# A change to a kernel

A Trainium2 kernel in Tile. Each change is traced through the code before it is run; then its result is given, and at the end why.

## The kernel

This version passes the check below. Parts that the changes do not touch are left out, as marked.

~~~python
# ... lines 1 to 3 stand in the diff
from concourse import mybir
F32 = mybir.dt.float32
F16 = mybir.dt.float16
BF16 = mybir.dt.bfloat16
I32 = mybir.dt.int32
U16 = mybir.dt.uint16
U8 = mybir.dt.uint8
AF = mybir.ActivationFunctionType
ALU = mybir.AluOpType
AX = mybir.AxisListType
PSUM = bass.MemoryType.PSUM
DRAM = bass.MemoryType.DRAM
P = 128
N = 1024
NT = N // P
C = 64
NB = 64
S = N // NB
GC = 8
NG = C // GC
NP = GC // 2
MAGIC = 12582912.0
NEVER = 4000.0
# ... lines 27 to 33 stand in the diff
    in_block = (r >= 0) & (r < 32) & (r // S == k % 2)
    parts = {
        "ident": (k == m),
        "noteye": (k != m),
        "onehot": (k == m) * 1.0 - (k == m + 2),
        "below": (k // S == m // S) & (k % S < m % S),
        "spread": in_block,
        "spread_lo": in_block & (r % S < 8),
        "spread_hi": in_block & (r % S >= 8),
        "gather": (m - 56 == k // 32 + 4 * (k // S % 2)),
        "bucket": np.broadcast_to(np.repeat(np.arange(NB), GC)[None, :], (P, NB * GC)),
        "place": np.broadcast_to(np.arange(N)[None, :], (P, N)),
        "parity": (k % 2 == np.arange(2)[None, :]),
        "bit": 2.0 ** (k % 8),
    }
    at, cols = {}, 0
    for name, a in parts.items():
# ... lines 51 to 60 stand in the diff
            return cp.tile(shape, dtype, name=name)
        c16 = {}
        with tc.tile_pool(name="setup", bufs=1) as sp, \
                tc.tile_pool(name="setup_ps", bufs=1, space=PSUM) as spp:
            tab = sp.tile([P, table.shape[1]], F32, name="tab")
            nc.sync.dma_start(tab, table)
            def part(name):
                a, n = at[name]
                return tab[:, a:a + n]
            for name in ("ident", "noteye", "onehot", "below", "spread", "spread_lo", "spread_hi",
                         "bucket", "place"):
                c16[name] = fixed("c_" + name, [P, at[name][1]], F16)
                nc.vector.tensor_copy(c16[name], part(name))
            ident = fixed("ident32", [P, P], F32)
            nc.vector.tensor_copy(ident, part("ident"))
            gather = fixed("gather32", [P, P], F32)
            nc.vector.tensor_copy(gather, part("gather"))
            parity = fixed("parity", [P, 2], F32)
            nc.vector.tensor_copy(parity, part("parity"))
            bit = fixed("bit", [P, 1], U16)
            nc.vector.tensor_copy(bit, part("bit"))
# ... lines 82 to 93 left out
            w0 = sp.tile([C, C], F32, name="w0")
            nc.sync.dma_start(w0, W0)
            w0t_ps = spp.tile([C, C], F32, name="w0t_ps")
# ... lines 97 to 115 left out
            whi = sp.tile([96, 2, P], F32, name="whi")
            nc.sync.dma_start(whi[:, :, 0:C], Whh.rearrange("(a p) h -> p a h", p=96))
            nc.sync.dma_start(whi[:, :, C:P], Wih.rearrange("(a p) h -> p a h", p=96))
            whi_ps = spp.tile([P, 2, 96], F32, name="whi_ps")
# ... lines 120 to 127 left out
            bi = sp.tile([1, 3 * C], F32, name="bi")
            nc.sync.dma_start(bi, bih[None, :])
            bh = sp.tile([1, 3 * C], F32, name="bh")
# ... lines 131 to 135 left out
            m1 = fixed("m1", [C, P], F32)
            nc.sync.dma_start(m1, M1)
            mb1c = fixed("mb1c", [P, 1], F32)
            nc.sync.dma_start(mb1c, mb1[:, None])
            m2 = fixed("m2", [P, C], F32)
            nc.sync.dma_start(m2, M2)
            mb2r = fixed("mb2r", [1, C], F32)
            nc.sync.dma_start(mb2r, mb2[None, :])
        lt = [fixed(f"lt{i}", [P, 3, 5 * P], BF16) for i in range(2)]
        for t in lt:
            nc.vector.memset(t, 0.0)
        with tc.For_i(0, B, 2) as b:
            with tc.tile_pool(name="pair", bufs=1) as gp:
                VT = [gp.tile([P, NT, N], F16, name=f"VT{g}") for g in range(2)]
                mB = [gp.tile([P, N], F16, name=f"mB{g}") for g in range(2)]
                X = [gp.tile([P, NT, C], F32, name=f"X{g}") for g in range(2)]
                H = gp.tile([P, NT, 2, C], F32, name="H")
# ... lines 153 to 166 stand in the diff
            tc.tile_pool(name="ga", bufs=3) as pa, \
            tc.tile_pool(name="gps", bufs=1, space=PSUM) as ps, \
            tc.tile_pool(name="gps2", bufs=2, space=PSUM) as ps2:
        mu8 = p1.tile([2 * NT, P], U8, name="mu8")
        nc.sync.dma_start(mu8, nodemask[bass.ds(b, 2), :].rearrange("g (t p) -> (g t) p", p=P))
        mf = p1.tile([2 * NT, P], F32, name="mf")
        nc.vector.tensor_copy(mf, mu8)
        mps = ps.tile([P, 2 * NT], F32, name="mps", tag="nm")
        nc.tensor.transpose(mps, mf, ident[:2 * NT, :2 * NT])
        nc.vector.tensor_copy(maskT, mps)
        aug = p1.tile([C + 1, N], F32, name="aug")
        nc.vector.memset(aug[C:C + 1, :], 1.0)
        def neighbours(g):
            AT = p2.tile([P, NT, N], F32, name="AT")
            CN = p1.tile([P, NT, N], F16, name="CN")
            cnt = p2.tile([P, NT], F32, name="cnt")
            for t in range(NT):
                A = pa.tile([P, N], F32, name="A")
# ... lines 185 to 195 left out
                    tp = ps2.tile([P, 4, P], F32, name="tp")
# ... lines 197 to 200 left out
            skip = p2.tile([P, NT], F32, name="skip")
            nc.vector.tensor_scalar(skip, cnt, 0.5, 0.25, op0=ALU.mult, op1=ALU.add)
            nc.vector.tensor_scalar(skip, skip, MAGIC, MAGIC, op0=ALU.add, op1=ALU.subtract)
            dil = p2.tile([P, NT], F32, name="dil")
# ... lines 205 to 225 left out
                nc.vector.tensor_tensor(d, d, c16["ident"], op=ALU.max)
# ... lines 227 to 233 left out
        def small(name):
            return (p2 if name == "h" else p1).tile([P, NT, C], F32, name=name)
        def norm(g, h):
            st = p2.tile([P, NT], F32, name="st")
            nc.vector.tensor_reduce(st, X[g], axis=AX.X, op=ALU.add)
            nc.vector.tensor_scalar(st, st, 1.0 / C, None, op0=ALU.mult)
            xc = small("xc")
            nc.vector.tensor_sub(xc, X[g], st[:, :, None].to_broadcast([P, NT, C]))
            sq = small("sq")
            nc.vector.tensor_mul(sq, xc, xc)
            va = p2.tile([P, NT], F32, name="va")
            nc.vector.tensor_reduce(va, sq, axis=AX.X, op=ALU.add)
            sd = p2.tile([P, NT], F32, name="sd")
            nc.scalar.activation(sd, va, AF.Sqrt, bias=eps, scale=1.0 / C)
            ri = p2.tile([P, NT], F32, name="ri")
            nc.vector.reciprocal(ri, sd)
            nc.vector.scalar_tensor_tensor(h, xc, 0.0, ri[:, :, None].to_broadcast([P, NT, C]),
                                           op0=ALU.max, op1=ALU.mult)
        def by_feature(AT, h, last=None):
            o = ps2.tile([C, N], F32, name="fm")
            for half in range(2):
                hs = slice(half * 512, (half + 1) * 512)
                for j in range(NT):
                    nc.tensor.matmul(o[:, hs], h[:, j, :], AT[:, j, hs], start=j == 0,
                                     stop=last is None and j == NT - 1)
                if last is not None:
                    for t in range(4 * half, 4 * half + 4):
                        nc.tensor.matmul(o[:, t * P:(t + 1) * P], last[:, t, :], ident, start=False,
                                         stop=t == 4 * half + 3)
            return o
        def by_node(lhsT, w):
            o = ps.tile([P, NT, C], F32, name="nm")
            for t in range(NT):
                nc.tensor.matmul(o[:, t, :], lhsT[:, t * P:(t + 1) * P], w, start=True, stop=True)
            return o
        def layers(g, AT):
# ... lines 270 to 272 left out
            aggT = p1.tile([P, N], F32, name="aggT", tag="cat")
# ... lines 274 to 277 left out
            cat = p1.tile([P, N], F32, name="cat")
            fm = ps2.tile([C, N], F32, name="fm")
# ... lines 280 to 282 left out
            fm = ps2.tile([C, N], F32, name="fm")
# ... lines 284 to 292 left out
                gates = ps2.tile([P, 4, 4 * C], F32, name="gates", tag="fm")
# ... lines 294 to 297 left out
                rz = p2.tile([P, 4, 2 * C], F32, name="rz")
# ... lines 299 to 303 left out
                hn = p2.tile([P, 4, C], F32, name="hn")
# ... lines 305 to 309 left out
            norm(g, h)
            t1 = ps.tile([P, NT, C], F32, name="nm")
            for t in range(NT):
                for j in range(NT):
                    nc.tensor.matmul(t1[:, t, :], AT[:, j, t * P:(t + 1) * P], h[:, j, :],
                                     start=j == 0, stop=j == NT - 1)
            t1s = small("t1s")
            nc.scalar.activation(t1s, t1, AF.Copy, scale=k22)
            rest = small("rest")
            nc.vector.tensor_scalar(rest, h, k02, None, op0=ALU.mult)
            nc.vector.scalar_tensor_tensor(rest, t1, kc[:, 1:2], rest, op0=ALU.mult, op1=ALU.add)
            nc.scalar.activation(aug[0:C, :], by_feature(AT, t1s, rest), AF.Copy)
            nc.vector.tensor_add(X[g], X[g], by_node(aug, wca))
            norm(g, H[:, :, g, :])
        for g in range(2):
            nc.scalar.dma_start(X[g], x[bass.ds(b + g, 1), :, :].rearrange("o (t p) f -> p (o t) f", p=P))
# ... lines 326 to 332 stand in the diff
        for t in range(NT):
            nc.tensor.transpose(hp[:, t * P:(t + 1) * P], H[:, t, :, :].rearrange("p g c -> p (g c)"), ident)
        bufs = [p.tile([P, N], F32, name=f"sv{i}") for i in range(2)]
        nc.scalar.activation(bufs[0], hp, AF.Copy)
        def sides(t, flip, width):
            v = t.rearrange("p (n w) -> p n w", w=width)
            hi = v[:, :, width // 2:]
            return v[:, :, :width // 2], hi[:, :, ::-1] if flip else hi
        steps = [(w == 2 ** k, w) for k in range(1, 11) for w in [2 ** i for i in range(k, 0, -1)]]
        taken = p.tile([P, len(steps), N // 2], F16, name="taken")
        for i, (flip, w) in enumerate(steps):
            a, c = sides(bufs[i % 2], flip, w)
            na, nc_ = sides(bufs[(i + 1) % 2], flip, w)
            tk = taken[:, i, :].rearrange("p (n w) -> p n w", w=w // 2)
            nc.vector.tensor_tensor(na, a, c, op=ALU.min)
            nc.vector.tensor_tensor(nc_, a, c, op=ALU.max)
            nc.vector.tensor_tensor(tk, a, c, op=ALU.is_gt)
        nc.sync.dma_start(sorted_v, bufs[len(steps) % 2])
        place = p.tile([P, N], F16, name="place")
        nc.vector.tensor_copy(place, c16["place"])
        for i, (flip, w) in reversed(list(enumerate(steps))):
            a, c = sides(place, flip, w)
            tk = taken[:, i, :].rearrange("p (n w) -> p n w", w=w // 2)
            dl = p.tile([P, N // 2], F16, name="dl", bufs=2)
            d = dl.rearrange("p (n w) -> p n w", w=w // 2)
            nc.vector.tensor_sub(d, c, a)
            nc.vector.tensor_mul(d, d, tk)
            nc.vector.tensor_add(a, a, d)
            nc.vector.tensor_sub(c, c, d)
        rp = ps.tile([P, N], F16, name="rp")
# ... lines 363 to 369 stand in the diff
            tc.tile_pool(name="qagg", bufs=1, space=PSUM) as pagg, \
            tc.tile_pool(name="qr", bufs=1, space=PSUM) as pr, \
            tc.tile_pool(name="qv", bufs=2, space=PSUM) as pv, \
            tc.tile_pool(name="qa", bufs=3, space=PSUM) as ps:
        kq, coef = [], []
        for n, (tau, wt) in enumerate(zip(TAUS, QWEIGHTS)):
            pos = p1.tile([P, N], F32, name="pos")
            nc.vector.tensor_scalar(pos, mB, tau, -tau, op0=ALU.mult, op1=ALU.add)
            fl = p1.tile([P, N], F32, name="fl")
            nc.vector.tensor_scalar(fl, pos, -0.375, MAGIC, op0=ALU.add, op1=ALU.add)
            lo = p1.tile([P, N], F16, name=f"klo{n}")
            nc.vector.tensor_scalar(lo, fl, MAGIC, None, op0=ALU.subtract)
            nc.vector.tensor_sub(pos, pos, lo)
            hi = p1.tile([P, N], F16, name=f"khi{n}")
            nc.vector.scalar_tensor_tensor(hi, pos, 0.0, lo, op0=ALU.is_gt, op1=ALU.add)
            clo = p1.tile([P, N], F16, name=f"clo{n}")
# ... lines 386 to 391 left out
        sh = [P, NT, C]
        ri = p1.tile(sh, I32, name="ri")
        nc.vector.tensor_copy(ri, rk)
        bki = p1.tile(sh, I32, name="bki")
        nc.vector.tensor_scalar(bki, ri, 4, None, op0=ALU.logical_shift_right)
        nc.vector.tensor_scalar(ri, ri, 15, None, op0=ALU.bitwise_and)
# ... lines 398 to 400 left out
        nc.vector.tensor_scalar(bki, ri, 255, None, op0=ALU.bitwise_and)
        blo = p1.tile(sh, F16, name="blo")
        nc.vector.tensor_copy(blo, bki)
        nc.vector.tensor_scalar(bki, ri, 8, None, op0=ALU.logical_shift_right)
# ... lines 405 to 424 left out
            both = p2.tile([P, NP, 2, S], F32, name="both")
# ... lines 426 to 449 left out
        def buckets(counts, q, half):
# ... lines 451 to 453 left out
            G = p1.tile([P, NP, 512], F16, name="G")
            nc.vector.tensor_tensor(G, cums, k, op=ALU.is_le)
            O = p2.tile([P, NP, 512], F16, name="O")
# ... lines 457 to 501 left out
        for gr in range(NG):
            ws, table = prepare(gr)
            for half in range(2):
                counts = count(ws, half)
                for q in range(6):
                    found = buckets(counts, q, half)
                    if waiting is not None:
                        places(*waiting)
                    waiting = (gr, table, q, half, *found)
        places(*waiting)
        zT = p1.tile([P, N], F32, name="zT", tag="pos")
        nc.vector.tensor_copy(zT[0:C, :], agg)
        h1 = p1.tile([P, N], F32, name="h1", tag="fl")
        for half in range(2):
            hs = slice(half * 512, (half + 1) * 512)
            o = ps.tile([P, 512], F32, name="a")
            nc.tensor.matmul(o, m1, zT[0:C, hs], start=True, stop=True)
            nc.scalar.activation(h1[:, hs], o, AF.Relu, bias=mb1c)
        y = ps.tile([P, NT, C], F32, name="y", tag="a")
        for t in range(NT):
            nc.tensor.matmul(y[:, t, :], h1[:, t * P:(t + 1) * P], m2, start=True, stop=False)
            nc.tensor.matmul(y[:, t, :], ones_row, mb2r, start=False, stop=True)
        ym = p1.tile([P, NT, C], F32, name="ym", tag="bki")
        mk = maskT[:, g * NT:(g + 1) * NT]
# ... lines 526 to 531 stand in the diff
def kernel(**inputs):
# ... lines 533 to 548 stand in the diff
~~~

## The check

Each version is built for the chip and then run in the instruction-level simulator with its race detector on. The run must end, and the outputs must be finite and agree with the reference within bounds. A version can fail by a data race, a semaphore race, a deadlock, NaN or inf, wrong values, a read of memory that it has not written, or a refusal by the build. The simulator fills memory that was never written with NaN and refuses most reads of bytes that still belong to an earlier tile. Tile gives a tile its slot at its first write; tiles of one tag take their slots in the order in which the code first writes them, while other ready work may be reordered; a deadlock over slots is found when the kernel is built. The race detector takes semaphore waits and drains, with what follows from them, as order. Queue order serves between TensorE's matmuls and transposes, except in the row-tile case below; on another engine it does not order a compute instruction's write after an earlier compute instruction's read, whatever the distance. It also counts as data races, when nothing orders them, two engines on one PSUM bank and 32-partition quadrant, reads included; two matmuls from different row tiles of one tiling mode into one bank and quadrant; and two Pool instructions in which different Q7 cores both read or both write the same 16 partitions, the cores being counted from each operand's start partition. A wait on an engine's compute instruction covers its earlier compute instructions. Most reads of SBUF or PSUM bytes last written under another tensor's name are refused, padding included.

## Change 1, to the kernel above

~~~diff
--- before.py
+++ after.py
@@ -1,3 +1,6 @@
+import contextlib
+import functools
+import itertools
 import numpy as np
 import concourse.bass as bass
 import concourse.tile as tile
@@ -27,7 +30,574 @@
 TAUS = (0.25, 0.5, 0.75)
 QWEIGHTS = (0.25, 0.5, 0.25)
 EPS = 1e-5
-def constants():
+GG = 4
+GT = GG * NT
+LIST = 24
+BINS = LIST + 1
+W = LIST + 3
+CLASSES = ((1, 25), (2, 15), (3, 13), (4, 12), (4, 10), (5, 9), (4, 8), (4, 7), (5, 6))
+BIG = 1e30
+def batcher(n):
+    full = 1
+    while full < n:
+        full *= 2
+    layers, p = [], 1
+    while p < full:
+        k = p
+        while k >= 1:
+            layer = [(i + j, i + j + k) for j in range(k % p, full - k, 2 * k) for i in range(k)
+                     if (i + j) // (2 * p) == (i + j + k) // (2 * p) and i + j + k < n]
+            if layer:
+                layers.append(layer)
+            k //= 2
+        p *= 2
+    return layers
+def needed(layers, places):
+    live, kept = set(places), []
+    for layer in reversed(layers):
+        k = [(a, b, a in live, b in live) for a, b in layer if a in live or b in live]
+        for a, b, _, _ in k:
+            live |= {a, b}
+        kept.append(k)
+    return kept[::-1]
+def progressions(s):
+    found, top = [], max(s) + 1
+    for st in sorted(s):
+        found.append((frozenset([st]), (st, 0, 1, 0, 1)))
+        for d in range(1, top):
+            run = [st]
+            while run[-1] + d in s:
+                run.append(run[-1] + d)
+                found.append((frozenset(run), (st, 0, 1, d, len(run))))
+                for e in range(d * (len(run) - 1) + 1, top):
+                    both, k = list(run), 1
+                    while all(x + k * e in s for x in run):
+                        both += [x + k * e for x in run]
+                        k += 1
+                        found.append((frozenset(both), (st, e, k, d, len(run))))
+    return found
+@functools.lru_cache(None)
+def covered(s):
+    s, groups = set(s), []
+    while s:
+        best = max(progressions(s), key=lambda r: (len(r[0]), -r[1][1]))
+        groups.append(best)
+        s -= best[0]
+    return groups
+@functools.lru_cache(None)
+def network(n, places, beam=200):
+    states = {(0,) * n: (0, ())}
+    for layer in needed(batcher(n), range(places)):
+        new = {}
+        for buf, (cost, ops) in states.items():
+            classes = {}
+            for a, b, la, lb in layer:
+                classes.setdefault((buf[a], buf[b], la, lb, b - a), []).append(a)
+            groups = [(*c, sorted(g), ap) for c, s in classes.items() for g, ap in covered(tuple(s))]
+            choices = [("lower", "upper", "both") if la and lb else ("min",) if la else ("max",)
+                       for _, _, la, lb, _, _, _ in groups]
+            if 3 ** sum(len(c) > 1 for c in choices) > 243:
+                choices = [[c[min(i, len(c) - 1)] for c in choices] for i in range(3)]
+            else:
+                choices = itertools.product(*choices)
+            for choice in choices:
+                to, made, paid = list(buf), [], cost
+                for (ba, bb, la, lb, d, g, ap), c in zip(groups, choice):
+                    lo, hi = ("min", ap, d, ba, bb), ("max", ap, d, ba, bb)
+                    if c == "lower":
+                        made += [(*lo, 1 - ba), (*hi, bb)]
+                    elif c == "upper":
+                        made += [(*hi, 1 - bb), (*lo, ba)]
+                    elif c == "both":
+                        made += [(*lo, 1 - ba), (*hi, 1 - bb)]
+                    else:
+                        made += [(*lo, ba)] if c == "min" else [(*hi, bb)]
+                    for x in g:
+                        if c in ("lower", "both"):
+                            to[x] = 1 - ba
+                        if c in ("upper", "both"):
+                            to[x + d] = 1 - bb
+                    paid += (2 if la and lb else 1) * (150 + 256 * len(g))
+                if tuple(to) not in new or new[tuple(to)][0] > paid:
+                    new[tuple(to)] = (paid, ops + tuple(made))
+        states = dict(sorted(new.items(), key=lambda s: s[1][0])[:beam])
+    buf, (_, ops) = min(states.items(), key=lambda s: (s[1][0], sum(s[0])))
+    return ops, buf
+def fast_constants():
+    k, m = np.arange(P)[:, None], np.arange(P)[None, :]
+    r = np.arange(-(NT - 1) * P, N)[None, :]
+    half = {
+        "keys": ((N - r) * (r != k)),
+        "before": (k < m),
+        "bins": np.broadcast_to((BINS - 1 - np.arange(BINS))[None, :], (P, BINS)),
+        "shift": np.broadcast_to(np.repeat(P * np.arange(NT), LIST)[None, :], (P, NT * LIST)),
+        "ordinal": np.broadcast_to(1 + np.arange(LIST)[None, :], (P, LIST)),
+    }
+    kmax = max(n for _, n in CLASSES)
+    cap = [n for tiles, n in CLASSES for _ in range(tiles)]
+    whole = {
+        "ident": (k == m),
+        "selfkey": N - (P * np.arange(NT)[None, :] + k),
+        "rowbase": np.broadcast_to(np.repeat(N * (1 + np.arange(GG)), NT)[None, :], (P, GT)),
+        "place": np.broadcast_to(np.repeat(np.arange(kmax), 5)[None, :], (P, 5 * kmax)),
+        "over": np.broadcast_to((1 + np.arange(LIST)[None, :] >= np.array(cap)[:, None])
+                                .reshape(1, GT * LIST), (P, GT * LIST)),
+    }
+    tables = []
+    for parts, dtype in ((half, np.float16), (whole, np.float32)):
+        at, cols = {}, 0
+        for name, a in parts.items():
+            at[name] = (cols, a.shape[1])
+            cols += a.shape[1]
+        tables += [np.concatenate([a.astype(dtype) for a in parts.values()], axis=1), at]
+    return tables
+class Fast:
+    def __init__(self, tc, half, whole, weights):
+        self.tc, self.nc = tc, tc.nc
+        (W0, W1, b1, W2, b2, Wih, bih, Whh, bhh, Wc, K, bc, M1, mb1, M2, mb2) = weights
+        nc = self.nc
+        self.stack = contextlib.ExitStack()
+        pool = lambda name, bufs, **k: self.stack.enter_context(tc.tile_pool(name=name, bufs=bufs, **k))
+        cp = pool("fconst", 1)
+        def fixed(name, shape, dtype):
+            return cp.tile(shape, dtype, name=name)
+        _, at16, _, at32 = fast_constants()
+        c16 = fixed("c16", [P, half.shape[1]], F16)
+        nc.scalar.dma_start(c16, half)
+        c32 = fixed("c32", [P, whole.shape[1]], F32)
+        nc.scalar.dma_start(c32, whole)
+        for at, c in ((at16, c16), (at32, c32)):
+            for name, (a, n) in at.items():
+                setattr(self, name, c[:, a:a + n])
+        ident = self.ident
+        self.ones16 = fixed("ones16", [P, GT * BINS], F16)
+        nc.vector.memset(self.ones16, 1.0)
+        self.ones_row = fixed("ones_row", [1, P], F32)
+        nc.vector.memset(self.ones_row, 1.0)
+        self.eps = fixed("eps", [P, 1], F32)
+        nc.vector.memset(self.eps, EPS)
+        self.over_sum = fixed("over_sum", [P, 16], F32)
+        nc.vector.memset(self.over_sum, 0.0)
+        with tc.tile_pool(name="fsetup", bufs=1) as sp, \
+                tc.tile_pool(name="fsetup_ps", bufs=1, space=PSUM) as spp:
+            w0 = sp.tile([C, C], F32, name="w0")
+            nc.sync.dma_start(w0, W0)
+            w0t_ps = spp.tile([C, C], F32, name="w0t_ps")
+            nc.tensor.transpose(w0t_ps, w0, ident[:C, :C])
+            self.w0t = fixed("w0t", [C, C], F32)
+            nc.vector.tensor_copy(self.w0t, w0t_ps)
+            self.w1 = fixed("w1", [C, C], F32)
+            nc.sync.dma_start(self.w1, W1)
+            self.b1c = fixed("b1c", [C, 1], F32)
+            nc.sync.dma_start(self.b1c, b1[:, None])
+            self.w2a = fixed("w2a", [C + 1, C], F32)
+            nc.sync.dma_start(self.w2a[:C, :], W2)
+            nc.sync.dma_start(self.w2a[C:C + 1, :], b2[None, :])
+            self.wca = fixed("wca", [C + 1, C], F32)
+            nc.sync.dma_start(self.wca[:C, :], Wc)
+            nc.sync.dma_start(self.wca[C:C + 1, :], bc[None, :])
+            self.kc = fixed("kc", [P, 3], F32)
+            nc.sync.dma_start(self.kc, K.rearrange("k o -> o k").to_broadcast([P, 3]))
+            self.k02 = fixed("k02", [P, 1], F32)
+            nc.vector.tensor_sub(self.k02, self.kc[:, 0:1], self.kc[:, 2:3])
+            self.k22 = fixed("k22", [P, 1], F32)
+            nc.vector.tensor_scalar(self.k22, self.kc[:, 2:3], 2.0, None, op0=ALU.mult)
+            whi = sp.tile([96, 2, P], F32, name="whi")
+            nc.sync.dma_start(whi[:, :, 0:C], Whh.rearrange("(a p) h -> p a h", p=96))
+            nc.sync.dma_start(whi[:, :, C:P], Wih.rearrange("(a p) h -> p a h", p=96))
+            whi_ps = spp.tile([P, 2, 96], F32, name="whi_ps")
+            for a in range(2):
+                nc.tensor.transpose(whi_ps[:, a, :], whi[:, a, :], ident[:96, :96])
+            wt = whi_ps.rearrange("p a g -> p (a g)")
+            self.wg = wg = fixed("wg", [P, 4 * C], F32)
+            nc.vector.memset(wg, 0.0)
+            nc.vector.tensor_copy(wg[:, 0:2 * C], wt[:, 0:2 * C])
+            nc.vector.tensor_copy(wg[C:P, 2 * C:3 * C], wt[C:P, 2 * C:3 * C])
+            nc.vector.tensor_copy(wg[0:C, 3 * C:4 * C], wt[0:C, 2 * C:3 * C])
+            bi = sp.tile([1, 3 * C], F32, name="bi")
+            nc.sync.dma_start(bi, bih[None, :])
+            bh = sp.tile([1, 3 * C], F32, name="bh")
+            nc.sync.dma_start(bh, bhh[None, :])
+            self.bg = bg = fixed("bg", [1, 4 * C], F32)
+            nc.vector.tensor_add(bg[:, 0:2 * C], bi[:, 0:2 * C], bh[:, 0:2 * C])
+            nc.vector.tensor_copy(bg[:, 2 * C:3 * C], bi[:, 2 * C:3 * C])
+            nc.vector.tensor_copy(bg[:, 3 * C:4 * C], bh[:, 2 * C:3 * C])
+            self.m1 = fixed("m1", [C, P], F32)
+            nc.sync.dma_start(self.m1, M1)
+            self.mb1c = fixed("mb1c", [P, 1], F32)
+            nc.sync.dma_start(self.mb1c, mb1[:, None])
+            self.m2 = fixed("m2", [P, C], F32)
+            nc.sync.dma_start(self.m2, M2)
+            self.mb2r = fixed("mb2r", [1, C], F32)
+            nc.sync.dma_start(self.mb2r, mb2[None, :])
+        self.pa = pool("fa", 2)
+        self.pat = pool("fat", 2)
+        self.p1 = pool("f1", 1)
+        self.p2 = pool("f2", 2)
+        self.pg = pool("fg", 2)
+        self.ps = pool("fps", 1, space=PSUM)
+        self.ps2 = pool("fps2", 2, space=PSUM)
+        self.pd = pool("fd", 2, space=DRAM)
+    def lists(self, b, g, adj, nodemask, pay, HT, d):
+        nc, p1, p2 = self.nc, self.p1, self.p2
+        cols = slice(g * NT, (g + 1) * NT)
+        AT = self.pat.tile([P, NT, N], F32, name="AT")
+        cand = p2.tile([P, NT, NB], F16, name="cand")
+        L = p2.tile([P, NT, LIST], F16, name="L")
+        sums = p2.tile([P, NT], F32, name="sums")
+        for t in range(NT):
+            A = self.pa.tile([P, N], F32, name="A")
+            nc.sync.dma_start(A, adj[b, t * P:(t + 1) * P, :])
+            key = p2.tile([P, N], F16, name="key")
+            nc.vector.scalar_tensor_tensor(key, A, 0.0, self.keys[:, (NT - 1 - t) * P:(NT - 1 - t) * P + N],
+                                           op0=ALU.is_gt, op1=ALU.mult, accum_out=sums[:, t:t + 1])
+            for s in range(NT):
+                nc.vector.max(out=cand[:, t, 8 * s:8 * s + 8], in_=key[:, s * P:(s + 1) * P])
+            for s in range(LIST // 8):
+                top = L[:, t, 8 * s:8 * s + 8]
+                nc.vector.max(out=top, in_=cand[:, t, :])
+                if s < LIST // 8 - 1:
+                    nc.vector.match_replace(out=cand[:, t, :], in_to_replace=top,
+                                            in_values=cand[:, t, :], imm_value=0.0)
+            for h in range(2):
+                tp = self.ps2.tile([P, 4, P], F32, name="tp")
+                for q in range(4):
+                    j = 4 * h + q
+                    nc.tensor.transpose(tp[:, q, :], A[:, j * P:(j + 1) * P], self.ident)
+                nc.scalar.activation(AT[:, 4 * h:4 * h + 4, t * P:(t + 1) * P], tp, AF.Copy)
+        mu8 = p1.tile([NT, P], U8, name="mu8")
+        nc.sync.dma_start(mu8, nodemask[b, :].rearrange("(t p) -> t p", p=P))
+        mf = p1.tile([NT, P], F32, name="mf")
+        nc.vector.tensor_copy(mf, mu8)
+        mps = self.ps.tile([P, NT], F32, name="mps", tag="nm")
+        nc.tensor.transpose(mps, mf, self.ident[:NT, :NT])
+        nc.vector.tensor_copy(pay[:, cols, LIST + 2], mps)
+        nc.vector.tensor_copy(pay[:, cols, 0], self.selfkey)
+        nc.vector.tensor_copy(pay[:, cols, LIST + 1], self.rowbase[:, cols])
+        def small(name):
+            return p2.tile([P, NT], F32, name=name)
+        def wide(name):
+            return p1.tile([P, NT, LIST], F16, name=name)
+        some = wide("some")
+        nc.vector.tensor_scalar(some, L, 0.0, None, op0=ALU.is_gt)
+        cnt = small("cnt")
+        nc.vector.tensor_reduce(cnt, some, axis=AX.X, op=ALU.add)
+        nc.vector.tensor_copy(d[:, cols], cnt)
+        found = small("found")
+        nc.vector.tensor_reduce(found, L, axis=AX.X, op=ALU.add)
+        nc.vector.tensor_sub(found, sums, found)
+        moved = wide("moved")
+        nc.vector.tensor_mul(moved, some, self.shift.rearrange("p (t k) -> p t k", k=LIST))
+        nc.vector.tensor_sub(L, L, moved)
+        nc.vector.tensor_reduce(self.over_sum[:, b:b + 1], found, axis=AX.X, op=ALU.max)
+        skip = small("skip")
+        nc.vector.tensor_scalar(skip, cnt, 0.5, 0.25, op0=ALU.mult, op1=ALU.add)
+        nc.vector.tensor_scalar(skip, skip, MAGIC, MAGIC, op0=ALU.add, op1=ALU.subtract)
+        dil = small("dil")
+        nc.vector.scalar_tensor_tensor(dil, cnt, 10.0, pay[:, cols, LIST + 2], op0=ALU.is_gt, op1=ALU.mult)
+        nc.vector.scalar_tensor_tensor(skip, skip, NEVER, dil, op0=ALU.subtract, op1=ALU.mult)
+        nc.vector.tensor_scalar(skip, skip, NEVER, None, op0=ALU.add)
+        left = L
+        for i in range(2):
+            if i:
+                nc.vector.tensor_scalar(skip, skip, 2.0, None, op0=ALU.mult)
+            hit = wide("hit")
+            nc.vector.tensor_tensor(hit, self.ordinal.rearrange("p (o k) -> p o k", o=1).to_broadcast([P, NT, LIST]),
+                                    skip[:, :, None].to_broadcast([P, NT, LIST]), op=ALU.is_equal)
+            gone = wide(f"gone{i}")
+            nc.vector.tensor_mul(gone, hit, L)
+            nc.vector.tensor_reduce(HT[:, :, C + i], gone, axis=AX.X, op=ALU.add)
+            rest = pay[:, cols, 1:LIST + 1] if i else wide("left")
+            nc.vector.tensor_sub(rest, left, gone)
+            left = rest
+        return AT
+    def layers(self, b, x, AT, HT, out):
+        nc, p1, p2, ps, ps2 = self.nc, self.p1, self.p2, self.ps, self.ps2
+        ident = self.ident
+        X = p2.tile([P, NT, C], F32, name="X")
+        nc.scalar.dma_start(X, x[b, :, :].rearrange("(t p) f -> p t f", p=P))
+        aug = p1.tile([C + 1, N], F32, name="aug")
+        nc.vector.memset(aug[C:C + 1, :], 1.0)
+        def small(name):
+            tag = {"rest": "xc", "m": "sq", "t1s": "sq"}.get(name, name)
+            return (p2 if name == "h" else p1).tile([P, NT, C], F32, name=name, tag=tag)
+        def norm(h):
+            st = p2.tile([P, NT], F32, name="st")
+            nc.vector.tensor_reduce(st, X, axis=AX.X, op=ALU.add)
+            nc.vector.tensor_scalar(st, st, 1.0 / C, None, op0=ALU.mult)
+            xc = small("xc")
+            nc.vector.tensor_sub(xc, X, st[:, :, None].to_broadcast([P, NT, C]))
+            sq = small("sq")
+            nc.vector.tensor_mul(sq, xc, xc)
+            va = p2.tile([P, NT], F32, name="va")
+            nc.vector.tensor_reduce(va, sq, axis=AX.X, op=ALU.add)
+            sd = p2.tile([P, NT], F32, name="sd")
+            nc.scalar.activation(sd, va, AF.Sqrt, bias=self.eps, scale=1.0 / C)
+            ri = p2.tile([P, NT], F32, name="ri")
+            nc.vector.reciprocal(ri, sd)
+            nc.vector.scalar_tensor_tensor(h, xc, 0.0, ri[:, :, None].to_broadcast([P, NT, C]),
+                                           op0=ALU.max, op1=ALU.mult)
+        def by_feature(h, last=None):
+            o = ps2.tile([C, N], F32, name="fm")
+            for half in range(2):
+                hs = slice(half * 512, (half + 1) * 512)
+                for j in range(NT):
+                    nc.tensor.matmul(o[:, hs], h[:, j, :], AT[:, j, hs], start=j == 0,
+                                     stop=last is None and j == NT - 1)
+                if last is not None:
+                    for t in range(4 * half, 4 * half + 4):
+                        nc.tensor.matmul(o[:, t * P:(t + 1) * P], last[:, t, :], ident, start=False,
+                                         stop=t == 4 * half + 3)
+            return o
+        def by_node(lhsT, w):
+            o = ps.tile([P, NT, C], F32, name="nm")
+            for t in range(NT):
+                nc.tensor.matmul(o[:, t, :], lhsT[:, t * P:(t + 1) * P], w, start=True, stop=True)
+            return o
+        h = small("h")
+        norm(h)
+        fm = by_feature(h)
+        aggT = p1.tile([P, N], F32, name="aggT", tag="cat")
+        nc.scalar.activation(aggT[0:C, :], fm, AF.Copy)
+        nc.vector.tensor_add(X, X, by_node(aggT[0:C, :], self.w0t))
+        h = small("h")
+        norm(h)
+        cat = p1.tile([P, N], F32, name="cat")
+        fm = ps2.tile([C, N], F32, name="fm")
+        for t in range(NT):
+            nc.tensor.transpose(fm[:, t * P:(t + 1) * P], h[:, t, :], ident)
+        nc.vector.tensor_copy(cat[0:C, :], fm)
+        fm = ps2.tile([C, N], F32, name="fm")
+        for half in range(2):
+            hs = slice(half * 512, (half + 1) * 512)
+            nc.tensor.matmul(fm[:, hs], self.w1, cat[0:C, hs], start=True, stop=True)
+        nc.scalar.activation(aug[0:C, :], fm, AF.Relu, bias=self.b1c)
+        m = small("m")
+        nc.scalar.activation(m, by_node(aug, self.w2a), AF.Relu)
+        nc.scalar.activation(cat[C:P, :], by_feature(m), AF.Relu)
+        for half in range(2):
+            ts = slice(4 * half, 4 * half + 4)
+            gates = ps2.tile([P, 4, 4 * C], F32, name="gates", tag="fm")
+            for t in range(4):
+                i = 4 * half + t
+                nc.tensor.matmul(gates[:, t, :], cat[:, i * P:(i + 1) * P], self.wg, start=True, stop=False)
+                nc.tensor.matmul(gates[:, t, :], self.ones_row, self.bg, start=False, stop=True)
+            rz = p1.tile([P, 4, 2 * C], F32, name="rz")
+            nc.scalar.activation(rz, gates[:, :, 0:2 * C], AF.Sigmoid)
+            n = p1.tile([P, 4, C], F32, name="n")
+            nc.vector.tensor_mul(n, rz[:, :, 0:C], gates[:, :, 3 * C:4 * C])
+            nc.vector.tensor_add(n, n, gates[:, :, 2 * C:3 * C])
+            nc.scalar.activation(n, n, AF.Tanh)
+            hn = p1.tile([P, 4, C], F32, name="hn")
+            nc.vector.tensor_sub(hn, h[:, ts, :], n)
+            nc.vector.tensor_mul(hn, hn, rz[:, :, C:2 * C])
+            nc.vector.tensor_add(hn, hn, n)
+            nc.vector.tensor_add(X[:, ts, :], X[:, ts, :], hn)
+        h = small("h")
+        norm(h)
+        t1 = ps.tile([P, NT, C], F32, name="nm")
+        for t in range(NT):
+            for j in range(NT):
+                nc.tensor.matmul(t1[:, t, :], AT[:, j, t * P:(t + 1) * P], h[:, j, :],
+                                 start=j == 0, stop=j == NT - 1)
+        t1s = small("t1s")
+        nc.scalar.activation(t1s, t1, AF.Copy, scale=self.k22)
+        rest = small("rest")
+        nc.vector.tensor_scalar(rest, h, self.k02, None, op0=ALU.mult)
+        nc.vector.scalar_tensor_tensor(rest, t1, self.kc[:, 1:2], rest, op0=ALU.mult, op1=ALU.add)
+        nc.scalar.activation(aug[0:C, :], by_feature(t1s, rest), AF.Copy)
+        nc.vector.tensor_add(X, X, by_node(aug, self.wca))
+        norm(HT[:, :, 0:C])
+        nc.scalar.dma_start(out[b * N:(b + 1) * N, :].rearrange("(t p) f -> p t f", p=P), X)
+    def positions(self, d, pay, gi, b0):
+        nc, p1, p2 = self.nc, self.p1, self.p2
+        sh = [P, GT, BINS]
+        one = p1.tile(sh, F16, name="one")
+        nc.vector.tensor_tensor(one, d[:, :, None].to_broadcast(sh),
+                                self.bins.rearrange("p (o k) -> p o k", o=1).to_broadcast(sh), op=ALU.is_equal)
+        flat = one.rearrange("p q k -> p (q k)")
+        parts = []
+        for lhs in (self.before, self.ones16[:, 0:P]):
+            o = self.ps2.tile([P, 2, 512], F32, name="cnts", tag="fm")
+            for h in range(2):
+                nc.tensor.matmul(o[:, h, 0:GT * BINS // 2], lhs,
+                                 flat[:, h * GT * BINS // 2:(h + 1) * GT * BINS // 2], start=True, stop=True)
+            parts.append(o)
+        within = p1.tile(sh, F32, name="within")
+        totals = p1.tile([P, BINS, GT], F32, name="totals")
+        before = p1.tile([P, BINS, GT], F32, name="sofar")
+        for h in range(2):
+            qs = slice(h * GT // 2, (h + 1) * GT // 2)
+            for to, o in ((within[:, qs, :], parts[0]), (totals[:, :, qs].rearrange("p k q -> p q k"), parts[1])):
+                nc.scalar.activation(to, o[:, h, 0:GT * BINS // 2].rearrange("p (q k) -> p q k", k=BINS), AF.Copy)
+        nc.vector.tensor_tensor_scan(before.rearrange("p k q -> p (k q)"), self.ones16,
+                                     totals.rearrange("p k q -> p (k q)"), 0.0, op0=ALU.mult, op1=ALU.add)
+        nc.vector.tensor_sub(before, before, totals)
+        nc.vector.tensor_add(within, within, before.rearrange("p k q -> p q k"))
+        nc.vector.tensor_mul(within, within, one)
+        at = p2.tile([P, GT], I32, name="at")
+        placef = p2.tile([P, GT], F32, name="placef")
+        nc.vector.tensor_reduce(placef, within, axis=AX.X, op=ALU.add)
+        nc.vector.tensor_copy(at, placef)
+        sorted_pay = self.pd.tile([GG * N, W], F32, name="sorted_pay")
+        for q in range(GT):
+            nc.gpsimd.indirect_dma_start(
+                out=sorted_pay, out_offset=bass.IndirectOffsetOnAxis(ap=at[:, q:q + 1], axis=0),
+                in_=pay[:, q, :], in_offset=None)
+        PS = p1.tile([P, GT, W], F32, name="PS")
+        nc.sync.dma_start(PS, sorted_pay.rearrange("(s p) w -> p s w", p=P))
+        idx = p1.tile([P, GT, LIST + 1], I32, name="idx")
+        nc.vector.scalar_tensor_tensor(idx, PS[:, :, 0:LIST + 1], -1.0,
+                                       PS[:, :, LIST + 1:LIST + 2].to_broadcast([P, GT, LIST + 1]),
+                                       op0=ALU.mult, op1=ALU.add)
+        to = p2.tile([P, GT], I32, name="to")
+        nc.vector.tensor_scalar(to, idx[:, :, 0], float(b0 * N), None, op0=ALU.add)
+        junk = p1.tile([P, GT, LIST], F32, name="junk", tag="within")
+        nc.vector.scalar_tensor_tensor(junk, PS[:, :, 1:LIST + 1], 0.0,
+                                       self.over.rearrange("p (q k) -> p q k", k=LIST),
+                                       op0=ALU.is_gt, op1=ALU.mult)
+        nc.vector.tensor_reduce(self.over_sum[:, 12 + gi:13 + gi], junk, axis=AX.XY, op=ALU.max)
+        return PS, idx, to
+    def quantiles(self, PS, idx, to, table, out):
+        nc = self.nc
+        first = 0
+        for tiles, n in CLASSES:
+            self.quantile_class(first, tiles, n, PS, idx, to, table, out)
+            first += tiles
+    def quantile_class(self, s0, T, n, PS, idx, to, table, out):
+        nc, p1, p2 = self.nc, self.p1, self.p2
+        ss = slice(s0, s0 + T)
+        R = C + 2
+        G = self.pg.tile([P, n, T, R], F32, name="G")
+        for t in range(T):
+            for k in range(n):
+                nc.gpsimd.indirect_dma_start(
+                    out=G[:, k, t, :], out_offset=None, in_=table,
+                    in_offset=bass.IndirectOffsetOnAxis(ap=idx[:, s0 + t, k:k + 1], axis=0))
+        sk = PS[:, ss, 0]
+        hits = p1.tile([P, n, T, 2], F32, name="hits")
+        for i in range(2):
+            nc.vector.tensor_tensor(hits[:, :, :, i], G[:, :, :, C + i],
+                                    sk[:, None, :].to_broadcast([P, n, T]), op=ALU.is_equal)
+        bad = p1.tile([P, n, T], F32, name="bad")
+        nc.vector.tensor_add(bad, hits[:, :, :, 0], hits[:, :, :, 1])
+        nc.vector.scalar_tensor_tensor(bad, PS[:, ss, 0:n].rearrange("p t k -> p k t"), 0.0, bad,
+                                       op0=ALU.is_equal, op1=ALU.add)
+        good = p1.tile([P, n, T], F32, name="good")
+        nc.vector.tensor_scalar(good, bad, 0.0, None, op0=ALU.is_equal)
+        m = p2.tile([P, T], F32, name="m_")
+        nc.vector.tensor_reduce(m, good.rearrange("p k t -> p t k"), axis=AX.X, op=ALU.add)
+        bufs = [p1.tile([P, n, T * C], F32, name=f"buf{i}") for i in range(2)]
+        nc.vector.scalar_tensor_tensor(
+            bufs[0].rearrange("p k (t c) -> p (k t) c", c=C),
+            bad.rearrange("p k t -> p (k t)")[:, :, None].to_broadcast([P, n * T, C]), BIG,
+            G[:, :, :, 0:C].rearrange("p k t c -> p (k t) c"), op0=ALU.mult, op1=ALU.add)
+        coef = p1.tile([P, n, T], F32, name="coef")
+        places = 1
+        for i, (tau, wt) in enumerate(zip(TAUS, QWEIGHTS)):
+            pos = p2.tile([P, T], F32, name="pos")
+            nc.vector.tensor_scalar(pos, m, tau, -tau, op0=ALU.mult, op1=ALU.add)
+            off = p1.tile([P, n, T], F32, name="off")
+            nc.vector.tensor_tensor(off, self.place.rearrange("p (k t) -> p k t", t=5)[:, 0:n, 0:T],
+                                    pos[:, None, :].to_broadcast([P, n, T]), op=ALU.subtract)
+            nc.vector.scalar_tensor_tensor(off, off, -1.0, off, op0=ALU.mult, op1=ALU.max)
+            nc.vector.tensor_scalar(off, off, -wt, wt, op0=ALU.mult, op1=ALU.add)
+            if i == 0:
+                nc.vector.tensor_scalar(coef, off, 0.0, None, op0=ALU.max)
+            else:
+                nc.vector.scalar_tensor_tensor(coef, off, 0.0, coef, op0=ALU.max, op1=ALU.add)
+            places = max(places, int(np.ceil(tau * (n - 1))) + 1)
+        def side(which, at, ap):
+            st, d1, n1, d2, n2 = ap
+            st += at
+            v = bufs[which]
+            if n2 == 1:
+                return v[:, st, :]
+            inner = lambda s: v[:, s:s + d2 * (n2 - 1) + 1:d2, :]
+            if n1 == 1:
+                return inner(st)
+            whole = v[:, st:st + d1 * n1, :] if st + d1 * n1 <= n else None
+            if whole is None:
+                return None
+            return whole.rearrange("p (a b) c -> p a b c", b=d1)[:, :, 0:d2 * (n2 - 1) + 1:d2, :]
+        ops, where = network(n, places)
+        for op, ap, dist, ba, bb, bo in ops:
+            f = ALU.min if op == "min" else ALU.max
+            o = (bo, 0 if op == "min" else dist)
+            aps = [side(ba, 0, ap), side(bb, dist, ap), side(*o, ap)]
+            if any(v is None for v in aps):
+                st, d1, n1, d2, n2 = ap
+                for i in range(n1):
+                    one = (st + i * d1, 0, 1, d2, n2)
+                    nc.vector.tensor_tensor(side(*o, one), side(ba, 0, one), side(bb, dist, one), op=f)
+            else:
+                nc.vector.tensor_tensor(aps[2], aps[0], aps[1], op=f)
+        k = 0
+        while k < places:
+            e = k
+            while e < places and where[e] == where[k]:
+                e += 1
+            v = bufs[where[k]][:, k:e, :].rearrange("p k (t c) -> p (k t) c", c=C)
+            nc.vector.tensor_mul(v, v, coef[:, k:e, :].rearrange("p k t -> p (k t)")[:, :, None]
+                                 .to_broadcast([P, (e - k) * T, C]))
+            k = e
+        cols = T * P
+        zp = self.ps2.tile([C, N], F32, name="zp", tag="fm")
+        for t in range(T):
+            o = zp[:, t * P:(t + 1) * P]
+            nc.tensor.matmul(o, G[:, 0, t, 0:C], self.ident, start=True, stop=False)
+            for k in range(places):
+                nc.tensor.matmul(o, bufs[where[k]][:, k, t * C:(t + 1) * C], self.ident, start=False,
+                                 stop=k == places - 1)
+        z = p1.tile([C, 5 * P], F32, name="z")
+        nc.scalar.activation(z[:, 0:cols], zp[:, 0:cols], AF.Copy)
+        hp = self.ps2.tile([P, N], F32, name="hp", tag="fm")
+        for a in range(0, cols, 512):
+            e = min(a + 512, cols)
+            nc.tensor.matmul(hp[:, a:e], self.m1, z[:, a:e], start=True, stop=True)
+        h1 = p1.tile([P, 5 * P], F32, name="h1")
+        nc.scalar.activation(h1[:, 0:cols], hp[:, 0:cols], AF.Relu, bias=self.mb1c)
+        y = self.ps.tile([P, 5, C], F32, name="y")
+        for t in range(T):
+            nc.tensor.matmul(y[:, t, :], h1[:, t * P:(t + 1) * P], self.m2, start=True, stop=False)
+            nc.tensor.matmul(y[:, t, :], self.ones_row, self.mb2r, start=False, stop=True)
+        ym = p2.tile([P, 5, C], F32, name="ym")
+        nc.vector.tensor_mul(ym[:, 0:T, :], y[:, 0:T, :],
+                             PS[:, ss, LIST + 2:LIST + 3].to_broadcast([P, T, C]))
+        for t in range(T):
+            nc.gpsimd.indirect_dma_start(
+                out=out, out_offset=bass.IndirectOffsetOnAxis(ap=to[:, s0 + t:s0 + t + 1], axis=0),
+                in_=ym[:, t, :], in_offset=None, compute_op=ALU.add)
+    def run(self, x, adj, nodemask, out):
+        nc, B = self.nc, x.shape[0]
+        for gi in range(B // GG):
+            pay = self.p1.tile([P, GT, W], F32, name="pay")
+            d = self.p2.tile([P, GT], F32, name="d")
+            table = self.pd.tile([GG * N + 1, C + 2], F32, name="table")
+            last = self.p2.tile([1, C + 2], F32, name="last")
+            nc.vector.memset(last, 0.0)
+            nc.sync.dma_start(table[GG * N:GG * N + 1, :], last)
+            for g in range(GG):
+                b = gi * GG + g
+                HT = self.p2.tile([P, NT, C + 2], F32, name="HT")
+                AT = self.lists(b, g, adj, nodemask, pay, HT, d)
+                self.layers(b, x, AT, HT, out)
+                nc.sync.dma_start(table[g * N:(g + 1) * N, :].rearrange("(t p) c -> p t c", p=P), HT)
+            PS, idx, to = self.positions(d, pay, gi, gi * GG)
+            self.quantiles(PS, idx, to, table, out)
+    def found_over(self):
+        nc = self.nc
+        any_ = self.p1.tile([P, 1], F32, name="any")
+        nc.vector.tensor_reduce(any_, self.over_sum, axis=AX.X, op=ALU.max)
+        nc.vector.tensor_scalar(any_, any_, 0.0, None, op0=ALU.is_gt)
+        o = self.ps.tile([P, 1], F32, name="anys", tag="nm")
+        ones = self.p1.tile([P, P], F32, name="ones_any")
+        nc.vector.memset(ones, 1.0)
+        nc.tensor.matmul(o, ones, any_, start=True, stop=True)
+        flag = self.p1.tile([1, 1], I32, name="flag")
+        nc.vector.tensor_copy(flag, o[0:1, :])
+        return nc.values_load(flag[0:1, 0:1], min_val=0, max_val=P)
+def general_constants():
     k = np.arange(P)[:, None]
     m = np.arange(P)[None, :]
     r = np.arange(224)[None, :] - 96
@@ -51,10 +621,10 @@
         at[name] = (cols, a.shape[1])
         cols += a.shape[1]
     return np.concatenate([a.astype(np.float32) for a in parts.values()], axis=1), at
-def gnn_kernel(tc, x, adj, nodemask, W0, W1, b1, W2, b2, Wih, bih, Whh, bhh, Wc, K, bc,
+def general_kernel(tc, x, adj, nodemask, W0, W1, b1, W2, b2, Wih, bih, Whh, bhh, Wc, K, bc,
                M1, mb1, M2, mb2, table, out):
     nc = tc.nc
-    _, at = constants()
+    _, at = general_constants()
     B = x.shape[0]
     with tc.tile_pool(name="const", bufs=1) as cp, tc.tile_pool(name="dram", bufs=2, space=DRAM) as dp:
         def fixed(name, shape, dtype):
@@ -153,14 +723,14 @@
                 maskT = gp.tile([P, 2 * NT], F32, name="maskT")
                 rank = gp.tile([P, NT, 2, C], F16, name="rank")
                 sorted_v = dp.tile([P, N], F32, name="sorted_v")
-                graph_layers(tc, b, x, adj, nodemask, VT, mB, X, H, maskT, c16, ident, ones16,
+                general_layers(tc, b, x, adj, nodemask, VT, mB, X, H, maskT, c16, ident, ones16,
                              ones_row, eps, w0t, w1, b1c, w2a, wca, kc, k02, k22, wg, bg)
-                sort_channels(tc, H, rank, sorted_v, c16, ident)
+                general_sort(tc, H, rank, sorted_v, c16, ident)
                 for g in range(2):
-                    quantile_layer(tc, b, g, VT[g], mB[g], X[g], H, maskT, rank, sorted_v, lt, c16,
+                    general_quantiles(tc, b, g, VT[g], mB[g], X[g], H, maskT, rank, sorted_v, lt, c16,
                                    ident, gather, parity, bit, bucket16, minus16, ones_row, one_i,
                                    m1, mb1c, m2, mb2r, out)
-def graph_layers(tc, b, x, adj, nodemask, VT, mB, X, H, maskT, c16, ident, ones16, ones_row, eps,
+def general_layers(tc, b, x, adj, nodemask, VT, mB, X, H, maskT, c16, ident, ones16, ones_row, eps,
                  w0t, w1, b1c, w2a, wca, kc, k02, k22, wg, bg):
     nc = tc.nc
     with tc.tile_pool(name="g1", bufs=1) as p1, tc.tile_pool(name="g2", bufs=2) as p2, \
@@ -326,7 +896,7 @@
         ATs = [neighbours(g) for g in range(2)]
         for g in range(2):
             layers(g, ATs[g])
-def sort_channels(tc, H, rank, sorted_v, c16, ident):
+def general_sort(tc, H, rank, sorted_v, c16, ident):
     nc = tc.nc
     with tc.tile_pool(name="so", bufs=1) as p, tc.tile_pool(name="sops", bufs=1, space=PSUM) as ps:
         hp = ps.tile([P, N], F32, name="hp")
@@ -363,7 +933,7 @@
         for t in range(NT):
             nc.tensor.transpose(rp[:, t * P:(t + 1) * P], place[:, t * P:(t + 1) * P], c16["ident"])
         nc.vector.tensor_copy(rank.rearrange("p t g c -> p (t g c)"), rp)
-def quantile_layer(tc, b, g, VT, mB, X, H, maskT, rank, sorted_v, lt, c16, ident, gather, parity, bit,
+def general_quantiles(tc, b, g, VT, mB, X, H, maskT, rank, sorted_v, lt, c16, ident, gather, parity, bit,
                    bucket16, minus16, ones_row, one_i, m1, mb1c, m2, mb2r, out):
     nc = tc.nc
     with tc.tile_pool(name="q1", bufs=1) as p1, tc.tile_pool(name="q2", bufs=2) as p2, \
@@ -526,6 +1096,14 @@
         nc.vector.tensor_mul(ym, y, mk[:, :, None].to_broadcast([P, NT, C]))
         nc.vector.tensor_add(ym, ym, X)
         nc.sync.dma_start(out[bass.ds(b + g, 1), :, :].rearrange("o (t p) f -> p (o t) f", p=P), ym)
+def gnn_kernel(tc, given, table, half, whole, out):
+    x, adj, nodemask, *weights = given
+    fast = Fast(tc, half, whole, weights)
+    with fast.stack:
+        fast.run(x, adj, nodemask, out.rearrange("b n c -> (b n) c"))
+        over = fast.found_over()
+    with tc.If(over > 0):
+        general_kernel(tc, *given, table, out)
 _INS = ["x", "adj", "nodemask", "L0_gnn_W", "L1_gnn_W1", "L1_gnn_b1", "L1_gnn_W2", "L1_gnn_b2",
         "L1_gnn_W_ih", "L1_gnn_b_ih", "L1_gnn_W_hh", "L1_gnn_b_hh", "L2_gnn_weight", "L2_gnn_K",
         "L2_gnn_bias", "L3_gnn_W1", "L3_gnn_b1", "L3_gnn_W2", "L3_gnn_b2"]
@@ -533,16 +1111,18 @@
     import concourse.bacc as bacc
     from concourse.bass_utils import run_bass_kernel_spmd
     nc = bacc.Bacc("TRN2", target_bir_lowering=False, num_devices=1)
+    half, _, whole, _ = fast_constants()
     arrays, args = {}, []
     given = [(name, np.ascontiguousarray(inputs[name])) for name in _INS]
-    for name, a in given + [("table", constants()[0])]:
+    for name, a in given + [("table", general_constants()[0]), ("half", half), ("whole", whole)]:
         if a.dtype == np.bool_:
             a = a.view(np.uint8)
         arrays[f"in_{name}"] = a
         args.append(nc.dram_tensor(f"in_{name}", a.shape, mybir.dt.from_np(a.dtype), kind="ExternalInput").ap())
     shape = arrays["in_x"].shape
-    args.append(nc.dram_tensor("out", shape, F32, kind="ExternalOutput").ap())
+    out = nc.dram_tensor("out", shape, F32, kind="ExternalOutput").ap()
+    *given, table, half, whole = args
     with tile.TileContext(nc) as tc:
-        gnn_kernel(tc, *args)
+        gnn_kernel(tc, given, table, half, whole, out)
     r = run_bass_kernel_spmd(nc, [arrays], core_ids=[0])
     return r.results[0]["out"]
~~~

### Trace

1. Hunks in order.
- Imports: no buffers.
- New class `Fast` and helpers. SBUF pools `fconst`, `fsetup`, `fa`(2), `fat`(2), `f1`(1), `f2`(2), `fg`(2); PSUM pools `fsetup_ps`, `fps`(1), `fps2`(2); DRAM pool `fd`(2). New indirect DMAs on `sorted_pay`, `table`, `out`.
- Five hunks rename functions to `general_*`.
- New `gnn_kernel`: fast path, `fast.stack` closes, `tc.If(over > 0)` runs the old kernel.
- `kernel`: inputs `half`, `whole`.

2. PSUM. `fps`: tag `nm` is [P,8,64] fp32 = 2048 B, 1 bank; `y` is [P,5,64] = 1280 B, 1 bank. `fps2`: `tp` 2048 B × 2 = 2 banks; tag `fm` at most 4096 B × 2 = 4 banks. Total 8 of 8. `fsetup_ps` closes before these pools open. `positions` holds two `cnts` tiles at once, `fm` has two slots. It fits exactly.

3. SBUF, bytes per partition, all pools open together on `self.stack`.
- `fconst`: `c16` has 1920+128+25+192+24 = 2289 columns × 2 = 4578, padded 4608. `c32` has 128+8+32+125+768 = 1061 × 4 = 4244, padded 4256. `ones16` 1600; `ones_row` 512; `eps` 32; `over_sum` 64; `w0t`, `w1`, `w2a`, `wca`, `m2`, `mb2r` 256 each = 1536; `b1c`, `kc`, `k02`, `k22`, `mb1c` 160; `wg`, `bg` 2048; `m1` 512. Sum 15328.
- `fa`: 4096 × 2 = 8192.
- `fat`: 8×1024×4 = 32768 × 2 = 65536.
- `fg`: `G` is n×T×66×4. n×T over `CLASSES`: 25, 30, 39, 48, 40, 45, 32, 28, 30; maximum 48, 12672 × 2 = 25344.
- `f1`: `mu8` 128, `mf` 512, six wide tiles (`some`, `moved`, `hit`, `gone0`, `gone1`, `left`) 384 each = 2304, `aug` 4096, `xc` 2048, `sq` 2048, `cat` 4096, `rz` 2048, `n` 1024, `hn` 1024, `one` 1600, `within` 3200 (`junk` 3072 shares it), `totals` 3200, `sofar` 3200, `PS` 3456, `idx` 3200, `hits` 384, `bad`/`good`/`coef`/`off` 768, `buf0`/`buf1` 48×64×4 = 12288 each = 24576, `z` 2560, `h1` 2560, `pay` 3456, `any` 32, `ones_any` 512, `flag` 32. Sum 72064.
- `f2`, one slot: `cand` 1024, `L` 384, `key` 2048, `X` 2048, `h` 2048, `HT` 2112, `ym` 1280, `last` 288, `at`/`placef`/`to`/`d` 512, eleven small tiles 352. Sum 12096 × 2 = 24192.
Total 15328+8192+65536+25344+72064+24192 = 210656. The Trainium skill, "SBUF — State Buffer", gives 224 KiB less 16 KiB scratch, about 208 KiB = 212992. The margin is 2336 B; the space fits on that figure.

4. Shared tags with one slot. Can `t1s` or `m` (tag `sq`) wait on a live tile? `sq` is last read by `tensor_reduce(va, sq, ...)`; `m` is last read in `by_feature(m)`, before the third `norm`. `rest` takes `xc` after `scalar_tensor_tensor(h, xc, ...)`; the fourth `norm` writes `xc` after `by_feature(t1s, rest)`. `cat` follows `aggT`'s last read in `by_node`. No cycle forms.

5. `lists`. For t=0 the key slice starts at column 896, r = 0..1023; for t=7 at column 0, r = −896..127. For node t·128+k and column j, r = j − 128t, the key is N − j + 128t, zero at j = 128t+k. Keys reach 1920, exact in fp16. `moved` subtracts 128t, leaving N − j, matching `selfkey`. `cand` takes 8 per 128-column segment, 64 = `NB`. A segment with more than 8 neighbours leaves `found` = `sums` − ΣL > 0, which raises the flag. `pay` columns 0, 1..24, 25, 26 and `HT` columns 0..65 are all written before their DMAs.

6. `over_sum` columns. `b:b+1` for b < B, and `12+gi`. The batch size is not printed. With B ≤ 12 the columns are disjoint; with B = 16 the `gi` writes overwrite columns 12..15 after or before the graphs' own writes, which only loses or mixes flags. `memset` covers all 16 columns.

7. `positions`. `d` is 0..24, `bins` 24..0, so exactly one bin matches. GT×BINS/2 = 400 ≤ 512 columns per bank; only 0:400 are read. The scan runs over (k q), so `at` = nodes in higher-degree bins + earlier columns + earlier partitions: a permutation of 0..4095. All rows of `sorted_pay` are written once. `idx` = `rowbase` − key = N·g + j. An empty key gives N(g+1): row 0 of the next graph, or row 4096, written from `last`. Those entries get `bad` from `PS == 0`. Tiles in `CLASSES` sum to 32 = GT.

8. The 32 scatters into `sorted_pay` name the whole tile as output, so Tile orders them and the read into `PS` by its access history. `table` is likewise a pool tile, written before the gathers.

9. `quantile_class` operands. `over` flags ordinal ≥ n; slots 1..n−1 are gathered, consistent. `bufs` entries: bad×1e30 + value, at most 3e30, finite. `coef` at place k is nonzero only for |k − pos| < 1 with pos ≤ 0.75(m−1) and m ≥ 1, so k ≤ m−1 and big entries meet 0: 1e30×0 = 0. For m=1, pos=0 and k=1 gives max(−wt+wt, 0) = 0.

10. Does the network read unwritten `buf1`? State `buf` starts all 0; an entry moves to buffer 1 only through an op writing `1 - ba` or `1 - bb`. In "lower", min goes to the other buffer first, then max in place reads unchanged inputs. In-place output overlaps one input exactly. In `side`, the two-level pattern is [P, a, b, c], and `whole` out of range falls back to per-run ops. Reads follow `buf`, which closes it.

11. Accumulation groups. `zp` t=0..3 share bank 0; each group finishes `stop=k == places - 1` before the next `start=True`, and matmuls finish in program order per the Trainium skill, "PSUM — Partial Sum Buffer". `y` pairs a 128-row matmul with the 1-row `ones_row` matmul into one bank; these differ in row size, and the check counts only row tiles of one tiling mode.

12. `out`. `layers` stores `X` with `nc.scalar.dma_start(out[b*N:(b+1)*N])`; the scatter-adds read and write `out` with the whole tensor as pattern and unique `to` values within each DMA. `out` is an external tensor, not a pool tile. Order rests on Tile tracking its accesses; the whole-tensor pattern overlaps every earlier store. No printed line adds another wait, apart from `table` depending on `HT`, which does not cover the `X` store.

13. Engine legality. No GpSimd operand is in PSUM; accumulate runs on GpSimd's queue. `tensor_sub(rest, left, gone)` mixes fp16 inputs with fp32 output. `tensor_reduce` outputs are fp32. `to` reads int32 through the fp32 ALU, values far below 2^24. `cat[C:P]` from `fm` is a single-input activation. `found_over` writes `flag` before `values_load`; the general path rewrites all of `out`.

14. No certain fault appears. Possible ones, by order met: an SBUF refusal (2336 B margin, if padding or reserve is larger), a builder refusal of a new operand form, then a race on `out`. The riskiest new access is the scatter-add on `out`, closed by its whole-tensor `out=out` operand under Tile's dependency tracking. The forecast is a pass, with refusal as the main alternative.

Verdict before the run: it passes the check (chance of passing: 57 in 100).

### Result

The version passed the check. It also gave the right result on a Trainium2 chip.

## Why change 1 passed

A near version read memory that it had not written, or went out of bounds:

~~~text
RuntimeError: Attempt to read data for sbuf tensor pay_150 (id: 30) accessed memory that's partially uninitialized
~~~

From that version to this one:

~~~diff
--- before.py
+++ after.py
@@ -35,5 +35,5 @@
 LIST = 24
 BINS = LIST + 1
-W = LIST + 4
+W = LIST + 3
 CLASSES = ((1, 25), (2, 15), (3, 13), (4, 12), (4, 10), (5, 9), (4, 8), (4, 7), (5, 6))
 BIG = 1e30
~~~

The full-width read of `pay` is where this change could most easily have broken. `positions` scatters whole rows with `in_=pay[:, q, :]`, so all `W` columns must be written first. `lists` writes column 0 (`self.selfkey`), columns 1..24 (`rest = pay[:, cols, 1:LIST + 1]` at `i` = 1), column 25 (`self.rowbase`) and column 26 (`mps`). That is 27 columns, for `cols` covering all 32 tiles over the four graphs. `W = LIST + 3` = 27 makes the tile exactly that wide, and no memset of `pay` exists to cover a spare column.

The near version had `W = LIST + 4` = 28, so column 27 had no writer. The message reports `pay_150` as "partially uninitialized". It names no instruction; the reader is likely the first scatter into `sorted_pay`, since the other read, `pay[:, cols, LIST + 2]`, takes a written column.

The deciding rule, that most reads may not cover unwritten bytes, comes from the message; the column count comes from the code. On a chip the spare column would only be copied into `sorted_pay` and `PS`, where no printed instruction uses it, so it would likely do no harm there (not run).

The trace in hindsight. One sentence of step 12 is too strong: "No printed line adds another wait". `X` has two slots in `f2`, so the load of `X` for graph g + 2 waits for the store of graph g, and `HT` and `table` follow that load; only the stores of a group's last two graphs lack such a wait. Step 5 decided it by listing the written `pay` columns 0, 1..24, 25, 26, which are all 27, though it never quoted `W = LIST + 3`. Step 14 ranked the scatter-add on `out` as riskiest, while the near version broke at `pay`. The SBUF total of 210656 B and the 8 PSUM banks recount correctly. Steps 8 and 12 rested on a guess about Tile's tracking of DRAM and indirect accesses. Step 6 rested on the unprinted batch size. The pass settles the space, operand-refusal and `out` race doubts for this build. It does not show whether the fallback ran, or whether columns of `over_sum` overlap and can lose a flag.

To carry over. When a tile is filled column by column and then moved whole by a DMA, compare its declared width with the union of the written columns; one spare column without a writer is a read of unwritten memory.
